# A change to a kernel

A Trainium2 kernel in Tile for eight cores. Each change is traced through the code before it is run; then its result is given, and at the end why.

## The inputs

From the reference program:

~~~python
kernel_name = 'mk_macaron_d1_jaxref_r4_55c593'
_drawn_inputs = setup_float32
def setup_float32(seed: int=0):
    np.random.seed(seed)
    _w = jnp.asarray
    def _L0_attn_setup():
        import jax, jax.numpy as jnp
        import numpy as np
        B, L, D = (4, 512, 512)
        E, N, DT, DC = (1024, 16, 128, 4)
        EPS = 1e-05
        key = jax.random.key(0)
        ks = jax.random.split(key, 12)
        s = lambda k, shape, scale: jax.random.normal(k, shape, jnp.float32) * scale
        return {'x': jax.random.normal(ks[0], (B, L, D), jnp.float32), 'norm_w': jnp.ones((D,), jnp.float32), 'W_skip': s(ks[1], (E, D), 0.02), 'W_in': s(ks[2], (E, D), 0.02), 'conv_w': s(ks[3], (E, 1, DC), 0.1), 'conv_b': jnp.zeros((E,), jnp.float32), 'Wd1': s(ks[4], (DT, E), 0.02), 'Wd2': s(ks[5], (E, DT), 0.02), 'bd2': jnp.zeros((E,), jnp.float32), 'WB': s(ks[6], (N, E), 0.02), 'WC': s(ks[7], (N, E), 0.02), 'A_log': s(ks[8], (E, N), 0.5), 'W_D': jnp.ones((E,), jnp.float32), 'W_out': s(ks[9], (D, E), 0.02)}
    _L0_attn_in = _L0_attn_setup()
    def _L0_ffn_setup():
        import jax, jax.numpy as jnp
        import numpy as np
        def _sparsify_2to4(h):
            B, S, I = h.shape
            g = h.reshape(B, S, I // 4, 4)
            a = jnp.abs(g)
            _, idx = jax.lax.top_k(a, 2)
            pos = jnp.arange(4)
            mask = (pos == idx[..., 0:1]) | (pos == idx[..., 1:2])
            return (g * mask.astype(g.dtype)).reshape(B, S, I)
        key = jax.random.key(0)
        k1, k2, k3, k4 = jax.random.split(key, 4)
        B, S, H, I = (4, 512, 512, 2048)
        x = jax.random.normal(k1, (B, S, H), dtype=jnp.float32)
        w_gate = jax.random.normal(k2, (H, I), dtype=jnp.float32) / np.sqrt(H)
        w_up = jax.random.normal(k3, (H, I), dtype=jnp.float32) / np.sqrt(H)
        w_down = jax.random.normal(k4, (I, H), dtype=jnp.float32) / np.sqrt(I)
        return {'x': x, 'w_gate': w_gate, 'w_up': w_up, 'w_down': w_down}
    _L0_ffn_in = _L0_ffn_setup()
    _d = {'L0_attn_x': _L0_attn_in['x'], 'L0_attn_norm_w': _L0_attn_in['norm_w'], 'L0_attn_W_skip': _L0_attn_in['W_skip'], 'L0_attn_W_in': _L0_attn_in['W_in'], 'L0_attn_conv_w': _L0_attn_in['conv_w'], 'L0_attn_conv_b': _L0_attn_in['conv_b'], 'L0_attn_Wd1': _L0_attn_in['Wd1'], 'L0_attn_Wd2': _L0_attn_in['Wd2'], 'L0_attn_bd2': _L0_attn_in['bd2'], 'L0_attn_WB': _L0_attn_in['WB'], 'L0_attn_WC': _L0_attn_in['WC'], 'L0_attn_A_log': _L0_attn_in['A_log'], 'L0_attn_W_D': _L0_attn_in['W_D'], 'L0_attn_W_out': _L0_attn_in['W_out'], 'L0_ffn_w_gate': _L0_ffn_in['w_gate'], 'L0_ffn_w_up': _L0_ffn_in['w_up'], 'L0_ffn_w_down': _L0_ffn_in['w_down']}
    _x0 = _d['L0_attn_x']
    _d['L0_attn_x'] = jax.random.normal(jax.random.fold_in(jax.random.key(0), 1), (8, 512, 512), dtype=_x0.dtype)
    del _x0
    return _d
def setup_float32(seed=0):
    import zlib
    import numpy as np
    out = dict(_drawn_inputs(seed))
    spreads = {'L0_attn_norm_w': (1.0, 0.2),
     'L0_attn_conv_b': (0.0, 0.1),
     'L0_attn_bd2': (0.0, 0.1),
     'L0_attn_W_D': (1.0, 0.2)}
    factors = {}
    for name, (base, spread) in spreads.items():
        noise = np.random.default_rng([zlib.crc32(name.encode()), seed]).standard_normal(out[name].shape)
        drawn = base * np.exp(spread * noise) if base else spread * noise
        out[name] = jnp.asarray(drawn.astype(out[name].dtype))
    for name, factor in factors.items():
        out[name] = (out[name] * factor).astype(out[name].dtype)
    return out
def setup_inputs():
    return {k: jnp.asarray(v).astype(jnp.bfloat16) for k, v in setup_float32(0).items()}
~~~

## The kernel

This version passes the check below.

~~~python
import contextlib
import concourse.bass as bass
import concourse.tile as tile
from concourse import mybir
A = mybir.AluOpType
F = mybir.ActivationFunctionType
BF = mybir.dt.bfloat16
F32 = mybir.dt.float32
F16 = mybir.dt.float16
U16 = mybir.dt.uint16
ENG = mybir.EngineType
P = 128
L, D, I, E, N, DT = 512, 512, 2048, 1024, 16, 128
H = L // 2
ET = E // P
HS = 16.0
EPS = 1e-5
NG = 4
S = H + 2
RESET = 1e25
def input_shard_spec():
    return {"L0_attn_x": (("core_a", "core_b", "hbm"), None, None)}
def kernel(tc, ins, outs):
    nc = tc.nc
    x = ins["L0_attn_x"]
    out = outs[0]
    with (
        tc.sbuf_pool(name="const", bufs=1, reuse_waits="tile") as cp,
        tc.sbuf_pool(name="wts", bufs=1, reuse_waits="tile") as wp,
        tc.sbuf_pool(name="res", bufs=1, reuse_waits="tile") as rp,
        contextlib.ExitStack() as early,
        tc.psum_pool(name="psb", bufs=1) as pp,
        tc.tile_pool(name="scr", bufs=1, space=bass.MemoryType.DRAM) as dp,
        tc.manual_schedule(engines={ENG.PE, ENG.Activation, ENG.DVE, ENG.Pool, ENG.SP}),
    ):
        ep0 = early.enter_context(tc.sbuf_pool(name="early0", bufs=1, side="right", reuse_waits="tile"))
        x_sb = ep0.tile([P, 4, D], BF, name="x_sb")
        xr = x[0].rearrange("(m p two) d -> two m p d", two=2, p=P)
        for m in range(4):
            (nc.sync if m < 2 else nc.scalar).dma_start(out=x_sb[:, m, :], in_=xr[m // 2, m % 2])
        negA = cp.tile([P, ET, N], F32, name="negA")
        alog = cp.tile([P, ET, N], BF, name="alog")
        with nc.allow_non_contiguous_dma(reason="small parameter"):
            nc.scalar.dma_start(out=alog[:], in_=ins["L0_attn_A_log"].rearrange("(t p) n -> p t n", p=P))
        tiny = cp.tile([P, 4], F32, name="tiny")
        nc.vector.memset(tiny[:], 0.0)
        nc.scalar.activation(negA[:], alog[:], F.Exp)
        nc.scalar.activation(tiny[:, 1:2], tiny[:, 0:1], F.Silu)
        ident = cp.tile([P, P], BF, name="ident")
        nc.gpsimd.memset(ident[:], 0.0)
        nc.gpsimd.affine_select(
            out=ident[:], in_=ident[:], compare_op=A.not_equal, fill=1.0, base=0,
            pattern=[[-1, P]], channel_multiplier=1,
        )
        mhalf = cp.tile([P, 1], F32, name="mhalf")
        nc.gpsimd.memset(mhalf[:], -0.5)
        ones16 = cp.tile([N, P], BF, name="ones16")
        nc.gpsimd.memset(ones16[:], 1.0)
        warm = cp.tile([P, 512], BF, name="warm")
        nc.vector.memset(warm[:], 0.0)
        wg = [wp.tile([P, 4, 512], BF, name=f"wg{g}") for g in range(4)]
        wu = [wp.tile([P, 4, 512], BF, name=f"wu{g}") for g in range(4)]
        wd = ep0.tile([P, 4, 4, D], BF, name="wd")
        wgr = ins["L0_ffn_w_gate"].rearrange("(p k) i -> p k i", k=4)
        wur = ins["L0_ffn_w_up"].rearrange("(p k) i -> p k i", k=4)
        for g in range(4):
            nc.sync.dma_start(out=wg[g][:], in_=wgr[:, :, g * 512 : (g + 1) * 512])
            nc.sync.dma_start(out=wu[g][:], in_=wur[:, :, g * 512 : (g + 1) * 512])
        praw = {}
        def params(name, shape, src):
            raw = cp.tile([P, *shape], BF, name=name + "_r")
            with nc.allow_non_contiguous_dma(reason="small parameter"):
                nc.sync.dma_start(out=raw[:], in_=src)
            t = cp.tile([P, *shape], F32, name=name)
            praw[name] = (t, raw)
            return t
        normw = params("normw", [4], ins["L0_attn_norm_w"].rearrange("(k p) -> p k", p=P))
        convw = params("convw", [ET, 4], ins["L0_attn_conv_w"].rearrange("(t p) o c -> p t (o c)", p=P))
        wD = params("wD", [ET], ins["L0_attn_W_D"].rearrange("(t p) -> p t", p=P))
        convb = params("convb", [ET], ins["L0_attn_conv_b"].rearrange("(t p) -> p t", p=P))
        bd2 = params("bd2", [ET], ins["L0_attn_bd2"].rearrange("(t p) -> p t", p=P))
        wdr = ins["L0_ffn_w_down"].rearrange("(g p k) h -> g p k h", g=4, p=P)
        for g in range(4):
            nc.sync.dma_start(out=wd[:, g, :, :], in_=wdr[g])
        WskT = ep0.tile([P, 4, E], BF, name="WskT")
        xT2 = ep0.tile([P, 4, L], BF, name="xT2")
        ep = early.enter_context(tc.sbuf_pool(name="early", bufs=1, side="right", reuse_waits="tile"))
        WinT = ep.tile([P, 4, E], BF, name="WinT")
        dgc = ep.tile([P, ET, 4, P], BF, name="dgc")
        WoT = wp.tile([P, ET, D], BF, name="WoT")
        Wd1T = ep.tile([P, ET, DT], BF, name="Wd1T")
        Wd2T = ep.tile([P, E], BF, name="Wd2T")
        WBCT = ep.tile([P, ET + 3, 2 * N], BF, name="WBCT")
        dgD = wp.tile([P, ET, P], BF, name="dgD")
        nc.gpsimd.memset(WBCT[:, ET:, :], 0.0)
        for k in range(4):
            nc.sync.dma_start_transpose(out=WinT[:, k, :], in_=ins["L0_attn_W_in"][:, k * P : (k + 1) * P])
        for k in range(4):
            nc.sync.dma_start_transpose(out=WskT[:, k, :], in_=ins["L0_attn_W_skip"][:, k * P : (k + 1) * P])
        for t in range(ET):
            cs = slice(t * P, (t + 1) * P)
            nc.sync.dma_start_transpose(out=WBCT[:, t, 0:N], in_=ins["L0_attn_WB"][:, cs])
            nc.sync.dma_start_transpose(out=WBCT[:, t, N:], in_=ins["L0_attn_WC"][:, cs])
            nc.sync.dma_start_transpose(out=Wd1T[:, t, :], in_=ins["L0_attn_Wd1"][:, cs])
        nc.sync.dma_start_transpose(out=Wd2T[:], in_=ins["L0_attn_Wd2"][:, :])
        for t in range(ET):
            nc.sync.dma_start_transpose(out=WoT[:, t, :], in_=ins["L0_attn_W_out"][:, t * P : (t + 1) * P])
        x1 = rp.tile([P, 4, D], F32, name="x1")
        PT = {}
        for i in range(2):
            PT[6 + i] = pp.tile([P, 512], F32, name=f"B{i}")
        def wides(pool, pre, n):
            for i in range(n):
                PT[f"w{i}"] = pool.tile([P, 4, H], F32, name=f"{pre}w{i}")
        def banks(pool, pre, ids):
            for i in ids:
                PT[i] = pool.tile([P, 512], F32, name=f"{pre}b{i}")
        def wide(i):
            return PT[f"w{i}"][:]
        def bank(i):
            return PT[i][:]
        def ln_stats(src, sp, m, eps):
            mv = sp.tile([P, 2], F32, name="mv", tag="mv", bufs=4)
            r = sp.tile([P, 1], F32, name="r", tag="r", bufs=4)
            ve = sp.tile([P, 1], F32, name="ve", tag="ve", bufs=4)
            st = sp.tile([P, 6], F32, name="st", tag="st", bufs=4)
            nc.vector.bn_stats(st[:], src[:, m, :])
            nc.vector.bn_aggr(mv[:], st[:])
            nc.gpsimd.tensor_scalar(ve[:], mv[:, 1:2], eps, None, A.add)
            nc.gpsimd.tensor_tensor(r[:], ve[:], mhalf[:], op=A.pow)
            return mv, r
        def ln_apply(src, dst, m, mvr):
            mv, r = mvr
            nc.vector.tensor_scalar(dst[:, m, :], src[:, m, :], mv[:, 0:1], r[:], A.subtract, A.mult)
        def pe_transpose(xln, b, m, strided):
            pt = bank(b).bitcast(BF)[:, 0 : 4 * P].rearrange("p (k c) -> p k c", k=4)
            for k in range(4):
                src = xln[:, m, k::4] if strided else xln[:, m, k * P : (k + 1) * P]
                nc.tensor.transpose(pt[:, k, :], src, ident[:])
            return pt
        def evac(pt, xT, m):
            nc.vector.tensor_copy(xT[:, :, m * P : (m + 1) * P], pt)
        rot = [0]
        def gu_mm(xT, g, c0, w, o=0):
            pts = []
            for w_ in (wg, wu):
                i = rot[0] % 3
                rot[0] += 1
                pt = wide(i)[:, :, o : o + w]
                for kk in range(4):
                    for k in range(4):
                        nc.tensor.matmul(
                            pt[:, kk, :], w_[g][:, k, kk::4],
                            xT[:, k, c0 : c0 + w], start=k == 0, stop=k == 3, skip_group_check=True,
                        )
                pts.append(pt)
            return pts
        def gu_post(fp, pts, hs, g, c0, w, fast):
            pg, pu = pts
            def tl(name, n, dt):
                return fp.tile([P, n, H], dt, name=name, tag=name, bufs=2)[:, :, 0:w]
            s = tl("s", 4, BF)
            nc.scalar.activation(s, pg, F.Silu)
            uv = tl("uv", 4, F16)
            nc.scalar.activation(uv, pu, F.Copy, scale=1.0 / HS)
            h = tl("h", 4, F16)
            nc.vector.tensor_tensor(h, uv, s, op=A.mult)
            key = tl("key", 4, U16)
            for kk in range(4):
                nc.vector.tensor_scalar(
                    key[:, kk, :], h[:, kk, :].bitcast(U16), 0x7FFC, 3 - kk, A.bitwise_and, A.bitwise_or
                )
            mx = tl("mx", 2, U16)
            mn = tl("mn", 2, U16)
            nc.vector.tensor_tensor(mx, key[:, 0:2, :], key[:, 2:4, :], op=A.max)
            nc.vector.tensor_tensor(mn, key[:, 0:2, :], key[:, 2:4, :], op=A.min)
            ta = tl("ta", 1, U16)
            tb = tl("tb", 1, U16)
            nc.vector.tensor_tensor(ta, mx[:, 0:1, :], mx[:, 1:2, :], op=A.min)
            nc.vector.tensor_tensor(tb, mn[:, 0:1, :], mn[:, 1:2, :], op=A.max)
            nc.vector.tensor_tensor(ta, ta, tb, op=A.max)
            mask = tl("mask", 4, F16)
            nc.vector.tensor_tensor(mask, key, ta.to_broadcast([P, 4, w]), op=A.is_ge)
            (nc.vector if fast else nc.gpsimd).tensor_tensor(hs[g][:, :, c0 : c0 + w], h, mask, op=A.mult)
        def gu(fp, xT, hs, g, c0, w, fast=False):
            gu_post(fp, gu_mm(xT, g, c0, w), hs, g, c0, w, fast)
        def down_mm(wd, hs, m, b, gs):
            po = bank(b)
            for g in gs:
                for kk in range(4):
                    nc.tensor.matmul(
                        po, hs[g][:, kk, m * P : (m + 1) * P], wd[:, g, kk, :],
                        start=g == 0 and kk == 0, stop=g == 3 and kk == 3, skip_group_check=True,
                    )
            return po
        ALL = range(4)
        f1ps = contextlib.ExitStack()
        with tc.sbuf_pool(name="f1", bufs=1, reuse_waits="tile") as fp:
            p6 = f1ps.enter_context(tc.psum_pool(name="psf1", bufs=1, reuse_waits="tile"))
            wides(p6, "f", 3)
            for i in range(14):
                nc.tensor.matmul(bank(6), warm[:, 0:P], warm[:], start=True, stop=True)
            xln = fp.tile([P, 4, D], BF, name="xln")
            xT = fp.tile([P, 4, L], BF, name="xT")
            hs = [fp.tile([P, 4, L], F16, name=f"hs{g}") for g in range(4)]
            def ln_half(hf):
                ms = (2 * hf, 2 * hf + 1)
                mvs = [ln_stats(x_sb, fp, m, EPS) for m in ms]
                for m, mvr in zip(ms, mvs):
                    ln_apply(x_sb, xln, m, mvr)
            def tr_half(hf):
                for m in (2 * hf, 2 * hf + 1):
                    evac(pe_transpose(xln, 6 + (m + 1) % 2, m, True), xT, m)
            ln_half(0)
            tr_half(0)
            pts0 = gu_mm(xT, 0, 0, H)
            ln_half(1)
            tr_half(1)
            nc.vector.tensor_scalar(negA[:], negA[:], -1.0, -1e-22, A.mult, A.min)
            def mk_dgc(t):
                nc.gpsimd.tensor_tensor(
                    dgc[:, t], ident[:].unsqueeze(1).to_broadcast([P, 4, P]),
                    praw["convw"][1][:, t, :].unsqueeze(2).to_broadcast([P, 4, P]), op=A.mult,
                )
            for g in ALL:
                pts = gu_mm(xT, g, 0, H) if g else pts0
                if g == 2:
                    for t, raw in praw.values():
                        nc.gpsimd.tensor_copy(t[:], raw[:])
                    nc.gpsimd.tensor_scalar(normw[:], normw[:], (1.0 + EPS) ** -0.5, None, A.mult)
                if g >= 2:
                    for t in range(2 * (g - 2), 2 * (g - 1)):
                        mk_dgc(t)
                gu_post(fp, pts, hs, g, 0, H, False)
            for g in ALL:
                pts = gu_mm(xT, g, H, H)
                if g < 3:
                    for t in range(4 + g, 5 + g if g < 2 else 8):
                        mk_dgc(t)
                for W in (WinT, WskT):
                    nc.vector.tensor_scalar(W[:, g, :], W[:, g, :], normw[:, g : g + 1], None, A.mult)
                gu_post(fp, pts, hs, g, H, H, g == 3)
            xln2 = fp.tile([P, 4, D], BF, name="xln2")
            E2 = EPS * EPS / (1.0 + EPS)
            def evac_x1(m, po):
                nc.vector.scalar_tensor_tensor(x1[:, m, :], po, 0.5 * HS, x_sb[:, m, :], A.mult, A.add)
            po = [None] * 4
            po[0] = down_mm(wd, hs, 0, 6, ALL)
            evac_x1(0, po[0])
            mv0 = ln_stats(x1, fp, 0, E2)
            po[1] = down_mm(wd, hs, 1, 7, ALL)
            ln_apply(x1, xln2, 0, mv0)
            evac_x1(1, po[1])
            mv1 = ln_stats(x1, fp, 1, E2)
            f1ps.close()
            p6 = f1ps.enter_context(tc.psum_pool(name="psm1", bufs=1, reuse_waits="tile"))
            banks(p6, "m", range(6))
            def proj(t, cs):
                for k in range(4):
                    nc.tensor.matmul(
                        bank(2 + t % 4)[:, cs], WinT[:, k, t * P : (t + 1) * P], xT2[:, k, cs],
                        start=k == 0, stop=k == 3, skip_group_check=True,
                    )
            po[2] = down_mm(wd, hs, 2, 0, ALL)
            ln_apply(x1, xln2, 1, mv1)
            evac(pe_transpose(xln2, 6, 0, False), xT2, 0)
            evac_x1(2, po[2])
            mv2 = ln_stats(x1, fp, 2, E2)
            evac(pe_transpose(xln2, 7, 1, False), xT2, 1)
            ln_apply(x1, xln2, 2, mv2)
            down_mm(wd, hs, 3, 1, range(3))
            evac(pe_transpose(xln2, 6, 2, False), xT2, 2)
            po[3] = down_mm(wd, hs, 3, 1, [3])
            evac_x1(3, po[3])
            mv3 = ln_stats(x1, fp, 3, E2)
            ln_apply(x1, xln2, 3, mv3)
            for t in range(4):
                proj(t, slice(0, 3 * P))
            evac(pe_transpose(xln2, 7, 3, False), xT2, 3)
            for t in range(4):
                proj(t, slice(3 * P, L))
            nc.gpsimd.tensor_tensor(
                dgD[:], ident[:].unsqueeze(1).to_broadcast([P, ET, P]),
                praw["wD"][1][:].unsqueeze(2).to_broadcast([P, ET, P]), op=A.mult,
            )
        with tc.sbuf_pool(name="mam", bufs=1, reuse_waits="tile") as mp:
            u = mp.tile([P, ET, L], BF, name="u")
            gt = mp.tile([P, ET, L], BF, name="gt")
            dgB = mp.tile([P, 2, N, P], BF, name="dgB")
            dgC = mp.tile([P, 2, 2, N, P], BF, name="dgC")
            Bbc = mp.tile([P, N, H], BF, name="Bbc")
            Cbc = mp.tile([P, NG, 2, H], BF, name="Cbc")
            cbb = mp.tile([P, H], BF, name="cbb")
            dl = mp.tile([P, ET, 3, S], BF, name="dl")
            du = mp.tile([P, ET, L], BF, name="du")
            bt = mp.tile([P, 6, 2 * N, 2], BF, name="bt")
            nc.gpsimd.memset(dl[:, :, 0, H:], 0.0)
            nc.gpsimd.memset(dl[:, :, 2, 1:2], RESET)
            dut, vt = {}, {}
            C2 = mp.tile([N, H], BF, name="C2")
            cbs = mp.tile([N, H], BF, name="cbs")
            def diags(dst, src, n):
                nc.vector.tensor_tensor(
                    dst.rearrange("p n (c w) -> p n c w", w=2),
                    ident[:].rearrange("p (c w) -> p c w", w=2).unsqueeze(1).to_broadcast([P, n, P // 2, 2]),
                    src.unsqueeze(2).to_broadcast([P, n, P // 2, 2]), op=A.mult,
                )
            def mk_dgB(n0, n):
                for lb in range(2):
                    diags(dgB[:, lb, n0 : n0 + n, :], bt[:, 2 + lb, n0 : n0 + n, :], n)
            def mk_dgC(a_, lb):
                diags(dgC[:, a_, lb], bt[:, (2 if a_ else 4) + lb, N:, :], N)
            def s_tr(t):
                dut[t] = mp.tile([P, 2, P], BF, name="duT", tag="duT", bufs=3)
                nc.sync.dma_start_transpose(out=dut[t][:], in_=du[:, t, H:])
            def s_v(t):
                vt[t] = mp.tile([P, H], BF, name="v", tag="v", bufs=2)
                nc.gpsimd.tensor_tensor(vt[t][:], du[:, t, 0:H], cbb[:], op=A.mult)
            with tc.sbuf_pool(name="m1", bufs=1, reuse_waits="tile") as sp:
                p1 = bank(0)
                pBCw = bank(1)
                pBC = pBCw[0 : 2 * N, :]
                ups = {}
                def conv(t):
                    up = ups[t]
                    last = t == ET - 1
                    pc = bank(6 + t % 2).rearrange("p (a k) -> p a k", a=2)
                    taps = [(0, 2, 1, 1), (0, 0, 1, 0), (1, 2, 0, 2), (1, 0, 0, 1)]
                    if last:
                        for c in (3, 1):
                            nc.tensor.matmul(
                                pc, dgc[:, t, c, :], up[:, :, (c + 1) // 2 : (c + 1) // 2 + H],
                                start=c == 3, stop=False, skip_group_check=True,
                            )
                    for i, (oh, c, ih, off) in enumerate(taps):
                        nc.tensor.matmul(
                            pc[:, oh, :], dgc[:, t, c, :], up[:, ih, off : off + H],
                            start=i == 0 and not last, stop=i == len(taps) - 1, skip_group_check=True,
                        )
                    src = pc
                    if not last:
                        src = sp.tile([P, 2, H], F32, name="cu", tag="cu", bufs=2)[:]
                        nc.vector.scalar_tensor_tensor(src, up[:, :, 2:], convw[:, t, 3:4], pc, A.mult, A.add)
                        nc.vector.scalar_tensor_tensor(src, up[:, :, 1 : 1 + H], convw[:, t, 1:2], src, A.mult, A.add)
                    nc.scalar.activation(
                        u[:, t, :].rearrange("p (a k) -> p a k", a=2), src, F.Silu, bias=convb[:, t : t + 1]
                    )
                def acc(t):
                    st, sp_ = t == 0, t == ET - 1
                    nc.tensor.matmul(p1, Wd1T[:, t, :], u[:, t, :], start=st, stop=sp_, skip_group_check=True)
                    nc.tensor.matmul(pBCw, WBCT[:, t : t + 4, :].rearrange("p t n -> p (t n)"), u[:, t, :], start=st, stop=sp_, skip_group_check=True)
                for t in range(ET + 3):
                    if t < ET:
                        b = 2 + t % 4
                        if t >= 4:
                            proj(t, slice(0, L))
                        up = sp.tile([P, 2, H + 2], BF, name="up", tag="up", bufs=4)
                        ups[t] = up
                        nc.gpsimd.memset(up[:, :, 0:2], 0.0)
                        nc.scalar.copy(up[:, :, 2:], bank(b).rearrange("p (a k) -> p a k", a=2))
                    if 0 <= t - 1 < ET:
                        conv(t - 1)
                    if 0 <= t - 3 < ET:
                        acc(t - 3)
                BC = sp.tile([2 * N, L], BF, name="BC")
                d1 = sp.tile([P, L], BF, name="d1")
                nc.scalar.activation(tiny[:, 2:3], tiny[:, 0:1], F.Softplus)
                nc.vector.tensor_copy(d1[:], p1)
                nc.vector.tensor_copy(BC[:], pBC)
                scr = dp.tile([2 * N, L], BF, name="scr")
                nc.sync.dma_start(out=scr[:], in_=BC[:])
                nc.sync.dma_start(out=C2[:], in_=scr[N:, 0:H])
                for n0 in range(0, N, NG):
                    nc.sync.dma_start(
                        out=Bbc[:, n0 : n0 + NG, :],
                        in_=scr[n0 : n0 + NG, 0:H].unsqueeze(0).to_broadcast([P, NG, H]),
                    )
                for a_, c0 in ((1, H), (0, 1)):
                    nc.sync.dma_start(
                        out=Cbc[:, :, a_, :],
                        in_=scr[2 * N - NG :, c0 : c0 + H].unsqueeze(0).to_broadcast([P, NG, H]),
                    )
                def sbank(t):
                    return 2 + t % 4 if t < 6 else t
                def skip_mm(i):
                    t, k = i // 4, i % 4
                    nc.tensor.matmul(
                        bank(sbank(t)), WskT[:, k, t * P : (t + 1) * P], xT2[:, k, :],
                        start=k == 0, stop=k == 3, skip_group_check=True,
                    )
                    if k == 3 and t < 6:
                        nc.vector.tensor_copy(gt[:, t, :], bank(sbank(t)))
                def dview(t):
                    flat = dl[:, t].rearrange("p a s -> p (a s)")
                    return flat[:, 0 : 2 * (S + 1)].rearrange("p (a s) -> p a s", s=S + 1)[:, :, 0:H]
                def delta(t):
                    pd = bank(6 + t % 2)
                    nc.tensor.matmul(pd, Wd2T[:, t * P : (t + 1) * P], d1[:], start=True, stop=True, skip_group_check=True)
                    nc.scalar.activation(
                        dview(t), pd.rearrange("p (a k) -> p a k", a=2), F.Softplus, bias=bd2[:, t : t + 1]
                    )
                def dsum(t):
                    nc.gpsimd.tensor_tensor(dl[:, t, 2, 2 : H + 1], dl[:, t, 0, 1:H], dl[:, t, 1, 2 : H + 1], op=A.add)
                def dmul(t):
                    (nc.gpsimd if t else nc.vector).tensor_tensor(
                        du[:, t, :].rearrange("p (a k) -> p a k", a=2), dview(t),
                        u[:, t, :].rearrange("p (a k) -> p a k", a=2), op=A.mult,
                    )
                def skips(n):
                    pos[0] = min(4 * ET, pos[0] + n)
                    for i in range(pos[0] - n, pos[0]):
                        skip_mm(i)
                pos = [0]
                skips(3)
                for t in range(ET):
                    delta(t)
                    if t == 0:
                        ptb = bank(1).bitcast(BF)[:, 0 : 12 * N].rearrange("p (a n) -> p a n", a=6)
                        for lb in range(6):
                            c0 = lb * P if lb < 4 else 1 + (lb - 4) * P
                            nc.tensor.transpose(ptb[:, lb, :], BC[:, c0 : c0 + P], ident[0 : 2 * N, 0 : 2 * N])
                        nc.vector.tensor_copy(bt[:], ptb.unsqueeze(3).to_broadcast([P, 6, 2 * N, 2]))
                        dsum(0)
                        dmul(0)
                        s_tr(0)
                    skips(1)
                    if t == 1:
                        mk_dgB(0, 4)
                    if t == 4:
                        nc.vector.tensor_tensor(cbs[:], BC[0:N, 0:H], C2[:], op=A.mult)
                    if 1 <= t < 5:
                        dmul(t)
                skips(6)
                nc.tensor.matmul(bank(1)[:, 0:H], ones16[:], cbs[:], start=True, stop=True, skip_group_check=True)
                nc.vector.tensor_copy(cbb[:], bank(1)[:, 0:H])
                mk_dgB(4, 12)
                skips(4)
                skips(4 * ET - pos[0])
            f1ps.close()
            early.close()
            with (
                tc.sbuf_pool(name="m3z", bufs=1, side="right", reuse_waits="tile") as zp,
                tc.sbuf_pool(name="m3", bufs=1, side="right", reuse_waits="tile") as sp,
            ):
                pyps = contextlib.ExitStack()
                pyp = pyps.enter_context(tc.psum_pool(name="pspy", bufs=1, reuse_waits="tile"))
                banks(pyp, "y", range(2))
                pbps = contextlib.ExitStack()
                wides(pbps.enter_context(tc.psum_pool(name="pspb", bufs=1, reuse_waits="tile")), "p", 2)
                GPT = N // NG
                G = ET * GPT
                at, bet, qt, pbt_, hwt, hTt, pyt, tht = ({} for _ in range(8))
                def s_exp(g):
                    t, n0 = g // GPT, (g % GPT) * NG
                    a = at[g] = sp.tile([P, 3, NG, H], F16, name="a", tag="a", bufs=4)
                    for j in range(NG):
                        nc.scalar.activation(a[:, :, j, :], dl[:, t, :, 1 : H + 1], F.Exp, scale=negA[:, t, n0 + j : n0 + j + 1])
                def s_be(g):
                    t, ng = g // GPT, g % GPT
                    b = bet[g] = sp.tile([P, NG, H], BF, name="be", tag="be", bufs=4)
                    nc.gpsimd.tensor_tensor(
                        b[:], Bbc[:, ng * NG : (ng + 1) * NG, :],
                        du[:, t, 0:H].unsqueeze(1).to_broadcast([P, NG, H]), op=A.mult,
                    )
                def s_py(t):
                    py = pyt[t] = bank(t % 2)
                    nc.tensor.matmul(py, dgD[:, t, :], u[:, t, :], start=True, stop=False, skip_group_check=True)
                    nc.tensor.matmul(py[:, 0:H], ident[:], vt[t][:], start=False, stop=False, skip_group_check=True)
                def s_q(g):
                    t, n0 = g // GPT, (g % GPT) * NG
                    q = qt[g] = sp.tile([P, NG, H], BF, name="q", tag="q", bufs=2)
                    nc.vector.tensor_tensor(q[:], at[g][:, 1], bet[g][:], op=A.mult)
                def s_pb(g):
                    t, n0 = g // GPT, (g % GPT) * NG
                    q = qt[g]
                    pb = pbt_[g] = wide(g % 2)
                    for j in range(0, NG, 2):
                        for lb in range(2):
                            nc.tensor.matmul(
                                pb[:, j : j + 2, lb * P : (lb + 1) * P], dut[t][:, lb, :],
                                dgB[:, lb, n0 + j : n0 + j + 2, :], start=lb == 0, stop=False, skip_group_check=True,
                            )
                    for j in range(0, NG, 2):
                        nc.tensor.matmul(pb[:, j : j + 2, :], ident[:], q[:, j : j + 2, :], start=False, stop=True, skip_group_check=True)
                def s_scan(g):
                    t, n0 = g // GPT, (g % GPT) * NG
                    a = at[g]
                    hw = hwt[g] = zp.tile([P, 2, NG, H], BF, name="hw", tag="hw", bufs=4)
                    nc.vector.tensor_tensor_scan(
                        hw[:, 1].rearrange("p n k -> p (n k)"), a[:, 2].rearrange("p n k -> p (n k)"),
                        pbt_[g].rearrange("p n k -> p (n k)"), 0.0, A.mult, A.add,
                    )
                    if g <= QS - 1:
                        s_q(g + 1)
                    if g >= QS - 1 and ok(g + 2):
                        s_q(g + 2)
                    if not w_pool(g):
                        s_w(g, nc.vector)
                def w_pool(g):
                    return 4 <= g < G - 3 and g % 2 == 0
                def s_w(g, eng):
                    hT = hTt[g] = zp.tile([P, 2, NG, 2, P], BF, name="hT", tag="hT", bufs=5)
                    halves = g >= G - 3
                    for a_ in (1, 0):
                        if a_ == 0:
                            eng.tensor_tensor(hwt[g][:, 0], at[g][:, 0], hwt[g][:, 1], op=A.mult)
                        if halves and g < GZ:
                            nc.sync.dma_start_transpose(
                                out=hT[:, a_].rearrange("p n b e -> p (n b) e"),
                                in_=hwt[g][:, a_].rearrange("p n k -> p (n k)"),
                            )
                    if halves and g < GZ:
                        return
                    if g < GZ:
                        nc.sync.dma_start_transpose(
                            out=hT[:].rearrange("p a n b e -> p (a n b) e"), in_=hwt[g][:].rearrange("p a n k -> p (a n k)")
                        )
                    else:
                        for a_ in (1, 0):
                            nc.vector.tensor_tensor(
                                hT[:, a_].rearrange("p n b e -> p n (b e)"), hwt[g][:, a_], Cbc[:, :, a_, :], op=A.mult
                            )
                def s_acc(g):
                    t, n0 = g // GPT, (g % GPT) * NG
                    py, hT = pyt[t], hTt[g]
                    for a_ in (1, 0):
                        for j in range(NG):
                            last = n0 + j == N - 1 and a_ == 0
                            if g >= GZ:
                                z = hT[:, a_, j].rearrange("p b e -> p (b e)")
                                c0, w = (H, H) if a_ else (1, H - 1)
                                nc.tensor.matmul(
                                    py[:, c0 : c0 + w], ident[:], z[:, 0:w], start=False, stop=last, skip_group_check=True
                                )
                                continue
                            for lb in range(2):
                                c0 = H + lb * P if a_ else 1 + lb * P
                                w = P - 1 if not a_ and lb else P
                                nc.tensor.matmul(
                                    py[:, c0 : c0 + w], hT[:, a_, j, lb, :], dgC[:, a_, lb, n0 + j, 0:w],
                                    start=False, stop=last and lb == 1, skip_group_check=True,
                                )
                def s_tanh(t):
                    th = tht[t] = sp.tile([P, L], BF, name="th", tag="th", bufs=2)
                    nc.scalar.activation(th[:], gt[:, t, :], F.Tanh, scale=0.5)
                def s_out(t):
                    for hf in range(2) if t == ET - 1 else range(1):
                        cs = slice(hf * H, (hf + 1) * H) if t == ET - 1 else slice(0, L)
                        th = tht[t][:, cs]
                        nc.vector.scalar_tensor_tensor(th, th, 1.0, pyt[t][:, cs], A.add, A.mult)
                        nc.vector.tensor_tensor(gt[:, t, cs], th, gt[:, t, cs], op=A.mult)
                OB = (6, 7, 4, 5)
                def outproj(m, ts):
                    for t in ts:
                        nc.tensor.matmul(
                            bank(OB[m]), gt[:, t, m * P : (m + 1) * P], WoT[:, t, :],
                            start=t == 0, stop=t == ET - 1, skip_group_check=True,
                        )
                def ok(g):
                    return 0 <= g < G
                LAG = 4
                QS = 6
                GZ = G - 1
                accd = [0]
                def accs(upto):
                    while accd[0] <= upto:
                        g = accd[0]
                        s_acc(g)
                        if g % GPT == GPT - 1:
                            outs_due.append(g // GPT)
                        accd[0] += 1
                outs_due = []
                for i in range(-3, G):
                    if ok(i + 3):
                        s_exp(i + 3)
                    if i == -3:
                        s_be(0)
                        s_be(1)
                        s_v(0)
                        dsum(1)
                        s_be(2)
                        for t in (6, 7):
                            nc.scalar.copy(gt[:, t, :], bank(t))
                    elif i == -1:
                        s_q(0)
                        s_pb(0)
                        s_tr(1)
                    elif i >= 0 and ok(i + 3):
                        s_be(i + 3)
                    if i >= QS and ok(i + 1):
                        s_pb(i + 1)
                    if ok(i - 1) and w_pool(i - 1):
                        s_w(i - 1, nc.gpsimd)
                    if ok(i):
                        s_scan(i)
                        if i == 0:
                            mk_dgC(1, 0)
                        if i < 6:
                            dsum(i + 2)
                        if i in (6, 9, 12):
                            dmul(3 + i // 3)
                        if 1 <= i < 4:
                            mk_dgC(*((0, 0), (1, 1), (0, 1))[i - 1])
                        if i < QS:
                            s_pb(i + 1)
                        if i % GPT == GPT - 2:
                            s_tanh(i // GPT)
                    if i > 0 and ok(i + 4) and (i + 4) % GPT == 0:
                        s_tr((i + 4) // GPT)
                    if ok(i + 2) and i + 2 > 0 and (i + 2) % GPT == 0:
                        s_v((i + 2) // GPT)
                    due, outs_due[:] = list(outs_due), []
                    for t in due:
                        s_out(t)
                    accs(i - LAG + max(0, min(2, i - G + 3)))
                    if i >= 0 and i % GPT == 1:
                        s_py(i // GPT)
                    if G - 3 <= i <= G - 2:
                        outproj(i - G + 3, range(ET - 2))
                for t in outs_due:
                    s_out(t)
                outs_due[:] = []
                accs(G - 1)
                s_out(ET - 1)
                pbps.close()
                banks(pyps.enter_context(tc.psum_pool(name="pspo", bufs=1, reuse_waits="tile")), "o", range(2, 6))
                outproj(0, [ET - 2])
                outproj(1, [ET - 2])
                outproj(2, range(2))
                outproj(0, [ET - 1])
                outproj(1, [ET - 1])
                outproj(2, range(2, ET))
                outproj(3, range(ET))
        with (
            tc.sbuf_pool(name="gath", bufs=1, reuse_waits="tile") as gp,
            tc.sbuf_pool(name="f2", bufs=1, reuse_waits="tile") as fp,
        ):
            mine = gp.tile([P, 4, D], BF, name="mine")
            pieces = [(0, 0, D), (1, 0, D), (2, 0, D), (3, 0, D // 2), (3, D // 2, D)]
            every = [gp.tile([P, 8, c1 - c0], BF, name=f"every{j}") for j, (m, c0, c1) in enumerate(pieces)]
            wd2 = fp.tile([P, 4, 4, D], BF, name="wd2")
            for g in range(4):
                nc.sync.dma_start(out=wd2[:, g, :, :], in_=wdr[g])
            xln = fp.tile([P, 4, D], BF, name="xlnb")
            xT = fp.tile([P, 4, L], BF, name="xTb")
            hs = [fp.tile([P, 4, L], F16, name=f"hsb{g}") for g in range(4)]
            mvs = {}
            def x1_add(m):
                nc.vector.scalar_tensor_tensor(x1[:, m, :], bank(OB[m]), 0.5, x1[:, m, :], A.mult, A.add)
            x1_add(0)
            mvs[0] = ln_stats(x1, fp, 0, EPS)
            x1_add(1)
            mvs[1] = ln_stats(x1, fp, 1, EPS)
            ln_apply(x1, xln, 0, mvs[0])
            evac(pe_transpose(xln, 6, 0, True), xT, 0)
            ln_apply(x1, xln, 1, mvs[1])
            x1_add(2)
            x1_add(3)
            pyps.close()
            f2ps = contextlib.ExitStack()
            wides(f2ps.enter_context(tc.psum_pool(name="psf2", bufs=1, reuse_waits="tile")), "g", 3)
            rot[0] = 0
            with tc.collective(replica_groups=[list(range(8))], shared_outs=[e[:] for e in every], sems=5) as cc:
                orr = out.rearrange("r (m p two) d -> two m p r d", two=2, p=P)
                def finish(m, po):
                    for j, (m_, c0, c1) in enumerate(pieces):
                        if m_ != m:
                            continue
                        nc.vector.scalar_tensor_tensor(
                            mine[:, m, c0:c1], po[:, c0:c1], 0.5 * HS, x1[:, m, c0:c1], A.mult, A.add
                        )
                        inc = cc.remote_dma_broadcast_einops(
                            every[j][:], mine[:, m, c0:c1], remote_sem=cc.sems[j], repeat="R p f -> S p R f"
                        )
                        cc.wait_inc(cc.sems[j], inc, acquire=[every[j][:]])
                        nc.sync.dma_start(out=orr[m // 2, m % 2][:, :, c0:c1], in_=every[j][:])
                def gate_up(g, w_, i, c0, w, o):
                    pt = wide(i)[:, :, o : o + w]
                    for kk in range(4):
                        for k in range(4):
                            nc.tensor.matmul(
                                pt[:, kk, :], w_[g][:, k, kk::4], xT[:, k, c0 : c0 + w],
                                start=k == 0, stop=k == 3, skip_group_check=True,
                            )
                gate_up(0, wg, 0, 0, P, 0)
                nc.scalar.copy(xT[:, :, P : 2 * P], pe_transpose(xln, 7, 1, True))
                gate_up(0, wu, 1, 0, P, 0)
                gate_up(0, wg, 0, P, P, P)
                gate_up(0, wu, 1, P, P, P)
                pts0 = [wide(0), wide(1)]
                for m in range(2, 4):
                    mvs[m] = ln_stats(x1, fp, m, EPS)
                for m in range(2, 4):
                    ln_apply(x1, xln, m, mvs[m])
                gate_up(1, wg, 2, 0, H, 0)
                evac(pe_transpose(xln, 6, 2, True), xT, 2)
                evac(pe_transpose(xln, 7, 3, True), xT, 3)
                gu_post(fp, pts0, hs, 0, 0, H, False)
                gate_up(1, wu, 0, 0, H, 0)
                pts1 = [wide(2), wide(0)]
                rot[0] = 1
                for g in range(1, 4):
                    gu_post(fp, pts1 if g == 1 else gu_mm(xT, g, 0, H), hs, g, 0, H, False)
                for g in ALL:
                    gu(fp, xT, hs, g, H, P, fast=True)
                    if g >= 2:
                        finish(g - 2, down_mm(wd2, hs, g - 2, 6 + g % 2, ALL))
                for g in ALL:
                    pts = gu_mm(xT, g, H + P, P)
                    if g == 2:
                        finish(2, po)
                    gu_post(fp, pts, hs, g, H + P, P, True)
                    if g == 1:
                        po = down_mm(wd2, hs, 2, 6, ALL)
                down_mm(wd2, hs, 3, 7, range(3))
                finish(3, down_mm(wd2, hs, 3, 7, [3]))
            f2ps.close()
~~~

## The check

Each version is built for the chip and then run in the instruction-level simulator with its race detector on. The run must end, and the outputs must be finite and agree with the reference within bounds. A version can fail by a data race, a semaphore race, a deadlock, NaN or inf, wrong values, a read of memory that it has not written, or a refusal by the build. The simulator fills memory that was never written with NaN and refuses most reads of bytes that still belong to an earlier tile. Tile gives a tile its slot at its first write; tiles of one tag take their slots in the order in which the code first writes them, while other ready work may be reordered; a deadlock over slots is found when the kernel is built. The race detector takes semaphore waits and drains, with what follows from them, as order. Queue order serves between TensorE's matmuls and transposes, except in the row-tile case below; on another engine it does not order a compute instruction's write after an earlier compute instruction's read, whatever the distance. It also counts as data races, when nothing orders them, two engines on one PSUM bank and 32-partition quadrant, reads included; two matmuls from different row tiles of one tiling mode into one bank and quadrant; and two Pool instructions in which different Q7 cores both read or both write the same 16 partitions, the cores being counted from each operand's start partition. A wait on an engine's compute instruction covers its earlier compute instructions. Most reads of SBUF or PSUM bytes last written under another tensor's name are refused, padding included.

## Change 1, to the kernel above

~~~diff
--- before.py
+++ after.py
@@ -288,7 +288,8 @@
             gt = mp.tile([P, ET, L], BF, name="gt")
             dgB = mp.tile([P, 2, N, P], BF, name="dgB")
             dgC = mp.tile([P, 2, 2, N, P], BF, name="dgC")
-            Bbc = mp.tile([P, N, H], BF, name="Bbc")
+            dgE = mp.tile([P, 2, N - NG, P], BF, name="dgE")
+            Bbc = mp.tile([P, NG, H], BF, name="Bbc")
             Cbc = mp.tile([P, NG, 2, H], BF, name="Cbc")
             cbb = mp.tile([P, H], BF, name="cbb")
             dl = mp.tile([P, ET, 3, S], BF, name="dl")
@@ -308,6 +309,8 @@
             def mk_dgB(n0, n):
                 for lb in range(2):
                     diags(dgB[:, lb, n0 : n0 + n, :], bt[:, 2 + lb, n0 : n0 + n, :], n)
+            def mk_dgE(lb):
+                diags(dgE[:, lb], bt[:, lb, NG:N, :], N - NG)
             def mk_dgC(a_, lb):
                 diags(dgC[:, a_, lb], bt[:, (2 if a_ else 4) + lb, N:, :], N)
             def s_tr(t):
@@ -370,11 +373,9 @@
                 scr = dp.tile([2 * N, L], BF, name="scr")
                 nc.sync.dma_start(out=scr[:], in_=BC[:])
                 nc.sync.dma_start(out=C2[:], in_=scr[N:, 0:H])
-                for n0 in range(0, N, NG):
-                    nc.sync.dma_start(
-                        out=Bbc[:, n0 : n0 + NG, :],
-                        in_=scr[n0 : n0 + NG, 0:H].unsqueeze(0).to_broadcast([P, NG, H]),
-                    )
+                def ld_B(dst, n0):
+                    nc.sync.dma_start(out=dst, in_=scr[n0 : n0 + NG, 0:H].unsqueeze(0).to_broadcast([P, NG, H]))
+                ld_B(Bbc[:], 0)
                 for a_, c0 in ((1, H), (0, 1)):
                     nc.sync.dma_start(
                         out=Cbc[:, :, a_, :],
@@ -453,13 +454,25 @@
                 def s_exp(g):
                     t, n0 = g // GPT, (g % GPT) * NG
                     a = at[g] = sp.tile([P, 3, NG, H], F16, name="a", tag="a", bufs=4)
+                    rows = 2 if prod(g) else 3
+                    if prod(g):
+                        nc.gpsimd.memset(a[:, 2, :, 0:1], 0.0)
                     for j in range(NG):
-                        nc.scalar.activation(a[:, :, j, :], dl[:, t, :, 1 : H + 1], F.Exp, scale=negA[:, t, n0 + j : n0 + j + 1])
+                        nc.scalar.activation(
+                            a[:, 0:rows, j, :], dl[:, t, 0:rows, 1 : H + 1], F.Exp, scale=negA[:, t, n0 + j : n0 + j + 1]
+                        )
+                def prod(g):
+                    return g >= GPT and g % GPT == 2
+                def rpath(g):
+                    return g >= GPT and g % GPT != 0
+                def s_prod(g):
+                    a = at[g]
+                    nc.vector.tensor_tensor(a[:, 2, :, 1:H], a[:, 0, :, 0 : H - 1], a[:, 1, :, 1:H], op=A.mult)
                 def s_be(g):
                     t, ng = g // GPT, g % GPT
-                    b = bet[g] = sp.tile([P, NG, H], BF, name="be", tag="be", bufs=4)
+                    b = bet[g] = sp.tile([P, NG, H], BF, name="be", tag="be", bufs=3)
                     nc.gpsimd.tensor_tensor(
-                        b[:], Bbc[:, ng * NG : (ng + 1) * NG, :],
+                        b[:], (bb[ng] if g < GPT and ng else Bbc)[:],
                         du[:, t, 0:H].unsqueeze(1).to_broadcast([P, NG, H]), op=A.mult,
                     )
                 def s_py(t):
@@ -469,7 +482,18 @@
                 def s_q(g):
                     t, n0 = g // GPT, (g % GPT) * NG
                     q = qt[g] = sp.tile([P, NG, H], BF, name="q", tag="q", bufs=2)
-                    nc.vector.tensor_tensor(q[:], at[g][:, 1], bet[g][:], op=A.mult)
+                    if rpath(g):
+                        nc.vector.tensor_tensor(
+                            q[:], at[g][:, 1], du[:, t, 0:H].unsqueeze(1).to_broadcast([P, NG, H]), op=A.mult
+                        )
+                        rT = qt[g] = sp.tile([P, NG, 2, P], BF, name="rT", tag="rT", bufs=3)
+                        nc.sync.dma_start_transpose(
+                            out=rT[:].rearrange("p n b e -> p (n b) e"), in_=q[:].rearrange("p n k -> p (n k)")
+                        )
+                    else:
+                        nc.vector.tensor_tensor(q[:], at[g][:, 1], bet[g][:], op=A.mult)
+                    if prod(g):
+                        s_prod(g)
                 def s_pb(g):
                     t, n0 = g // GPT, (g % GPT) * NG
                     q = qt[g]
@@ -480,6 +504,14 @@
                                 pb[:, j : j + 2, lb * P : (lb + 1) * P], dut[t][:, lb, :],
                                 dgB[:, lb, n0 + j : n0 + j + 2, :], start=lb == 0, stop=False, skip_group_check=True,
                             )
+                    if rpath(g):
+                        for j in range(NG):
+                            for lb in range(2):
+                                nc.tensor.matmul(
+                                    pb[:, j, lb * P : (lb + 1) * P], q[:, j, lb, :], dgE[:, lb, n0 + j - NG, :],
+                                    start=False, stop=True, skip_group_check=True,
+                                )
+                        return
                     for j in range(0, NG, 2):
                         nc.tensor.matmul(pb[:, j : j + 2, :], ident[:], q[:, j : j + 2, :], start=False, stop=True, skip_group_check=True)
                 def s_scan(g):
@@ -490,14 +522,17 @@
                         hw[:, 1].rearrange("p n k -> p (n k)"), a[:, 2].rearrange("p n k -> p (n k)"),
                         pbt_[g].rearrange("p n k -> p (n k)"), 0.0, A.mult, A.add,
                     )
+                    if not w_pool(g) and g == 0:
+                        s_w(g, nc.vector)
+                        mk_dgC(1, 0)
                     if g <= QS - 1:
                         s_q(g + 1)
                     if g >= QS - 1 and ok(g + 2):
                         s_q(g + 2)
-                    if not w_pool(g):
+                    if not w_pool(g) and g:
                         s_w(g, nc.vector)
                 def w_pool(g):
-                    return 4 <= g < G - 3 and g % 2 == 0
+                    return 2 <= g < G - 3
                 def s_w(g, eng):
                     hT = hTt[g] = zp.tile([P, 2, NG, 2, P], BF, name="hT", tag="hT", bufs=5)
                     halves = g >= G - 3
@@ -559,7 +594,7 @@
                 def ok(g):
                     return 0 <= g < G
                 LAG = 4
-                QS = 6
+                QS = 3
                 GZ = G - 1
                 accd = [0]
                 def accs(upto):
@@ -574,6 +609,10 @@
                     if ok(i + 3):
                         s_exp(i + 3)
                     if i == -3:
+                        bb = {}
+                        for ng in range(1, GPT):
+                            bb[ng] = sp.tile([P, NG, H], BF, name="bb", tag="rT", bufs=3)
+                            ld_B(bb[ng][:], ng * NG)
                         s_be(0)
                         s_be(1)
                         s_v(0)
@@ -585,7 +624,7 @@
                         s_q(0)
                         s_pb(0)
                         s_tr(1)
-                    elif i >= 0 and ok(i + 3):
+                    elif i >= 0 and ok(i + 3) and not rpath(i + 3):
                         s_be(i + 3)
                     if i >= QS and ok(i + 1):
                         s_pb(i + 1)
@@ -593,8 +632,8 @@
                         s_w(i - 1, nc.gpsimd)
                     if ok(i):
                         s_scan(i)
-                        if i == 0:
-                            mk_dgC(1, 0)
+                        if 1 <= i < 3:
+                            mk_dgE(i - 1)
                         if i < 6:
                             dsum(i + 2)
                         if i in (6, 9, 12):
~~~

### Trace

1. The diff, hunk by hunk.
- Pool `mam`: new `dgE` [P,2,12,128] bf16; `Bbc` shrinks from 16 to 4 rows.
- `mk_dgE(lb)` writes `dgE[:, lb]` from `bt[:, lb, 4:16]` on DVE.
- Four `Bbc` DMAs become `ld_B`, with one call for rows 0..3.
- `s_exp`: for `prod(g)` only rows 0..1 get Exp, and Pool zeroes `a[:, 2, :, 0:1]`. New `prod`, `rpath`, `s_prod`. Tag `be` drops from 4 to 3 bufs and reads `bb[ng]` for g=1..3.
- `s_q`: on `rpath`, `q = a1*du`, DMA-transposed into a new tile of tag `rT` (3 bufs).
- `s_pb`: on `rpath`, eight matmuls of `rT` with `dgE` into `wide(g % 2)`.
- `s_scan`: `s_w(0)` and `mk_dgC(1, 0)` move ahead of `s_q(1)`. `w_pool` becomes 2..28.
- `QS` goes from 6 to 3.
- At i=-3, three `bb` tiles under tag `rT` are loaded from `scr`.
- `s_be` is skipped on `rpath`; `mk_dgE(0)` at i=1, `mk_dgE(1)` at i=2.

2. Space. `mam`: `dgE` +6144 B, `Bbc` 8192→2048, −6144 B; net 0. `m3`: `be` −2048 B, tag `rT` 3×2048 = +6144 B; net +4096 B per partition. Does the peak fit?
- `wts`: wg 16384, wu 16384, WoT 8192, dgD 2048 = 43008. `res`: x1 8192.
- `const`: roughly 3 KiB.
- `mam`: u 8192, gt 8192, dgB 8192, dgC 16384, dgE 6144, Bbc 2048, Cbc 4096, cbb 512, dl 12384, du 8192, bt 768, C2 512, cbs 512, duT 1536, v 1024 = 78688.
- `m3z`: hw 16384, hT 20480 = 36864.
- `m3`: a 24576, be 6144, q 4096, th 2048, rT 6144 = 43008.
- Without `const`: 43008+8192+78688+36864+43008 = 209760 B.
- The Trainium skill, "SBUF — State Buffer", gives about 208 KiB usable, about 212,800 B. That leaves about 3,000 B for `const`.
- `const` raw bytes: negA 512, alog 256, tiny 16, ident 256, mhalf 4, ones16 256, warm 1024, normw 8+16, convw 64+128, wD, convb, bd2 24+24... corrected: 16+32 each = 144. Sum 2684 B.
- Total 212444 B, about 350 B under the limit. With 32-byte rounding per partition (tiny, mhalf, normw twice, three 16-byte raws) `const` becomes 2684+16+28+24+16+48 = 2816; total 212576, about 200 B under. `dl` 12384 is a multiple of 32. It fits narrowly; the exact usable size is not printed.

3. `rpath` and `prod`. G=32, GPT=4. `rpath` is true for g=5,6,7,9,…,31. `s_be` runs for g=0,1,2 (i=-3), 3 (i=0), 4 (i=1), 8, 12, …, 28. `s_q` reads `bet[g]` only for those g. `Bbc` holds n=0..3, which is ng=0 for g=0,4,8,…; `bb[ng]` holds rows `ng*NG`, right for g=1..3.

4. Call order with QS=3. `s_q(0)`, `s_pb(0)` at i=-1. `s_scan(0)`: q1; scan 1: q2; scan 2: q3 and q4; scan g≥3: q(g+2). `s_q(4)` at i=2 needs `bet[4]` (i=1) and `at[4]` (i=1), both present. `s_pb(1..3)` run after scans 0..2; `s_pb(4)` at the head of i=3; `s_pb(5)` at i=4, after `s_q(5)` at i=3. `dut[1]` comes from i=-1; `dut[2]` from i=4, used by `s_pb(8)` at i=7. Every dictionary entry exists before use.

5. Are `du` tiles written before the new direct read? `s_q(g)` reads `du[:, t]` at i=g−2. `dmul(1..4)` run in the m1 phase; `dmul(5)` at i=6, `dmul(6)` at i=9, `dmul(7)` at i=12. First reads: t=5 at `s_be(20)`, i=17. All precede.

6. Slot cycles.
- `rT`: `bb[1..3]` take all 3 slots. Readers are `s_be(1)`, `s_be(2)` at i=-3 and `s_be(3)` at i=0. rT5 is written at i=3, rT6 at i=4, rT7 at i=5, each after those readers. rT9 (i=7) takes rT5's slot, read by `s_pb(5)` at i=4.
- `be` with 3 bufs: be3 at i=0 needs be0 released by `s_q(0)` at i=-1; be4 at i=1 needs `s_q(1)` from i=0; be8 at i=5 needs `s_q(2)`.
- `q` with 2 bufs: q4 at i=2 needs `s_pb(2)` from i=1; q3 needs `s_pb(1)`; q5 at i=3 needs `s_pb(3)` from i=2; q6 needs `s_pb(4)` at i=3; q7 needs the transpose of q5.
- `a` with 4 bufs on Pool: the memset for g=6 is issued at the head of i=3 and needs a2 released. a2's last reader is `s_w(2)`. `w_pool(2)` is now true, so `s_w(2, nc.gpsimd)` is issued at i=3 by `if ok(i - 1) and w_pool(i - 1)`, which stands after `s_exp(i + 3)` in the loop body.

7. Following that last point. The kernel runs under `tc.manual_schedule` with `ENG.Pool` listed, so Pool keeps the written order. At i=3 the Pool stream holds `memset(a6[:, 2, :, 0:1])` first, then `tensor_tensor(hwt[2][:, 0], at[2][:, 0], hwt[2][:, 1])`. The live `a` tiles are a2, a3, a4, a5: a2 written at i=-1, a3 at i=0, a4 at i=1, a5 at i=2. All four slots are taken. The memset is a6's first write and needs a slot.
- a2 is freed only by `s_w(2)` on Pool, behind the memset.
- a3 is freed by `s_w(3)` on Pool at i=4, a4 and a5 by later Pool `s_w` calls, also behind it.
No slot can be freed until the memset runs, and the memset cannot run without a slot. In the passing code the first write of `a` was on ACT, so a later-written Pool reader could still run first; the new Pool memset closes the cycle on one in-order queue. The Trainium skill, "PSUM — Partial Sum Buffer", states the GpSimd queue is strict FIFO. The same pattern repeats at g=10 (i=7, `s_w(6)`), 14, …, 30 (`s_w(26)`). Whether the manual schedule lets ready Pool work pass a blocked write is not printed; if it did, `s_w(2)` needs only scan 2, and the cycle would open.

8. Remaining values. `s_prod`: row 2 at k≥1 should be exp(A·(dl0[k'] + dl1[k'+1])). `dsum` sets `dl[2, c] = dl[0, c-1] + dl[1, c]` for c=2..H; `a` index k is c=k+1, so a2[k] = a0[k−1]·a1[k], matching the slices. a2[0] was exp(A·1e25) = 0, matching the memset.

9. `rpath` matmuls. `rT[:, j, lb]` is [position, e] as stationary; `dgE[:, lb, n−4]` is diag of `bt[:, lb]`, the transpose of `BC` columns 0..255, the same half `Bbc` broadcast. The result is a1·du·B. n−4 runs 0..11. `dgE` is written at i=1,2, before `s_pb(5)` at i=4. Each write lies in one bank with `start=False` after the `dgB` matmuls. The transpose is issued from SP like the others, bf16 to SBUF.

10. Weighing. Values, PSUM use and first writes close. Space fits by about 200 B on the figure of about 212,800 B, so a refusal for space is possible but not shown. The slot cycle on tag `a` between the Pool memset of g=6 and the Pool `s_w(2)` follows from the written order under the manual schedule and would be found at build. The forecast is a deadlock.

Verdict before the run: it deadlocks (chance of passing: 22 in 100).

### Result

The version deadlocked.

~~~text
concourse.bass_interp.DeadlockException: Deadlock detected!
Tile a_1306 (needed by I-1307, InstMemset from kernel.py::459) is waiting for a slot of tag 'a' (without tag= or offset=, a tile's tag is its name) of pool 'm3' (bufs=4); all of that tag's slots are held by a_1220, a_1235, a_1257, a_1282.
If the tiles on a line above must be live at the same time, raise bufs= for their tag or give some of them another tag.
Core 0, ins I-1309, InstActivation from kernel.py::461 deadlocked waiting for instruction I-1308, InstActivation from kernel.py::461 to start in instruction I-1309
Core 0, ins I-1310, InstActivation from kernel.py::461 deadlocked waiting for instruction I-1309, InstActivation from kernel.py::461 to start in instruction I-1310
Core 0, ins I-1319, InstTensorTensor from kernel.py::541 deadlocked waiting for instruction I-1307, InstMemset from kernel.py::459 to start in instruction I-1319
Core 0, ins I-1320, InstDmaTransposeAnt from kernel.py::550 deadlocked waiting for instruction I-1319, InstTensorTensor from kernel.py::541 to complete in instruction I-1320
Core 0, ins I-1326, InstDmaTransposeAnt from kernel.py::490 deadlocked waiting for instruction I-1320, InstDmaTransposeAnt from kernel.py::550 to start in instruction I-1326
Core 0, ins I-1327, InstTensorTensor from kernel.py::404 deadlocked waiting for instruction I-1319, InstTensorTensor from kernel.py::541 to start in instruction I-1327
Core 0, ins I-1330, InstActivation from kernel.py::461 deadlocked waiting for instruction I-1307, InstMemset from kernel.py::459 to start in instruction I-1330
Core 0, ins I-1331, InstActivation from kernel.py::461 d
~~~

## Trying a fix

Step 7 found it: a_1306 is a6, I-1307 its Pool memset in `s_exp(6)`, and I-1319 the Pool multiply of `s_w(2)` behind it, the last reader of one of the four slots. The zeroing must leave `s_exp`; `s_prod` on DVE suits, before the scan and after `s_w(2)`.

~~~diff
--- before.py
+++ after.py
@@ -456,6 +456,4 @@
                     a = at[g] = sp.tile([P, 3, NG, H], F16, name="a", tag="a", bufs=4)
                     rows = 2 if prod(g) else 3
-                    if prod(g):
-                        nc.gpsimd.memset(a[:, 2, :, 0:1], 0.0)
                     for j in range(NG):
                         nc.scalar.activation(
@@ -468,4 +466,5 @@
                 def s_prod(g):
                     a = at[g]
+                    nc.vector.memset(a[:, 2, :, 0:1], 0.0)
                     nc.vector.tensor_tensor(a[:, 2, :, 1:H], a[:, 0, :, 0 : H - 1], a[:, 1, :, 1:H], op=A.mult)
                 def s_be(g):
~~~

The first write of every `a` tile is an Exp on ACT again, so Pool reaches `s_w(2)` and frees a2. The zero lands in `s_q(6)`, inside `s_scan(4)`, ahead of scan 6, and no space is added. The other tags recount without a cycle. Hidden risks are the narrow space total and the rounding of the product row; a pass is likely. Chance of passing: 80 in 100.

The patched version passed the check.

The run confirms that no cycle remains once the zeroing leaves `s_exp`, and that space, values and races hold under the check; the patched version was not run on a chip. The patch cures the fault. The try's "must leave `s_exp`" was too strong: the cycle needed the memset to be on Pool, ahead of `s_w(2)`, and a memset by VectorE in `s_exp` would not stand before `s_w(2)` in Pool's queue; no run tested that form. The patch gives up the zeroing on Pool: DVE now carries seven small memsets, for g=6 to g=30. The loop shows another place, after `s_w(i - 1, nc.gpsimd)`.

## Why change 1 failed

A tile gets its slot at its first write, and the slot returns only after the last use of the tile that holds it; the check's description gives the first half, the message shows the second. Before the change the first write of tag `a` was always the ScalarE Exp. With all four slots held it stalled only ScalarE, while Pool or VectorE, whichever ran that `s_w`, went on and freed one.

On a chip. The build stops while the instructions are being ordered, so no program exists and nothing reaches a chip.

The trace in hindsight. The forecast before the first run was right. Step 7 decided it. Its doubt about Pool work passing a blocked write rested on unprinted behaviour; the message settles it: I-1319 waits for I-1307.

Step 5's "First reads: t=5 at `s_be(20)`, i=17" is false: `s_tr(5)` reads `du[:, 5]` at i=16, still after `dmul(5)` at i=6.

Step 2's margin rested on an unprinted usable size. The patched version has the same tiles and passed, so space fits.

To carry over. When a change makes a different engine the first writer of a tile in a full tag under a manual schedule, list the last use of each tile holding a slot. If all of them stand later in the new writer's own queue, or wait for something that does, no slot can free.
